# A change to a kernel

A Trainium2 kernel in raw Bass. Each change is traced through the code before it is run; then its result is given, and at the end why.

## The inputs

The reference program's inputs, by name, type and shape:

~~~text
x: float32 [8, 256, 1024]
itok_B_0_2: int32 [8]
condB_thresholds: float32 [8]
condB_deltas: float32 [8]
condB_zeropoints: float32 [8]
itok_B_3_7: int32 [8]
L0_cond_W: float32 [1024, 1024]
L0_cond_lora_A: float32 [5, 1024, 32]
L0_cond_lora_B_w: float32 [1024, 32]
L2_cond_weight: float32 [8, 1024, 1024]
L3_cond_A: float32 [8, 1024, 16]
L3_cond_B: float32 [8, 16, 1024]
~~~

## The kernel

This version passes the check below. Parts that the changes do not touch are left out, as marked.

~~~python
from contextlib import ExitStack
import concourse.bass as bass
import numpy as np
from concourse import mybir
ALU = mybir.AluOpType
ACT = mybir.ActivationFunctionType
F32 = mybir.dt.float32
F32R = mybir.dt.float32r
F8 = mybir.dt.float8e5
I8 = mybir.dt.int8
I32 = mybir.dt.int32
P = 128
B, S, D = 8, 256, 1024
T = D // P
BW = T * S
HW = BW // 2
CW = BW // 4
HALF = T // 2
QUAD = 32
R0 = 32
R3 = 16
G = 8
TOP_LEVEL = 63.0
ROUND = 12582912.0
# ... lines 25 to 31 stand in the diff
LAST_ORDER = (0, 3, 1, 2)
UNITS = ((0, 0, HW), (0, HW, HW)) + tuple((b, 0, BW) for b in range(1, B - 1))\
    + tuple((B - 1, first * S, (end - first) * S) for first, end in zip(PARTS, PARTS[1:]))
LAST = len(UNITS) - len(PARTS) + 1
# ... lines 36 to 42 stand in the diff
        def ps(name, shape):
            return ctx.enter_context(nc.psum_tensor(name, shape, F32))
        def sem(name):
# ... lines 46 to 52 stand in the diff
        x2 = sb("x2", [P, SLOTS, BW], F32)
        quant = sb("quant", [P, BW], F32)
        magnitude = sb("magnitude", [P, BW], F32)
        cand = sb("cand", [P, CANDS, BW], F32)
        mask = sb("mask", [P, MASKS, BW], F8)
        x3 = sb("x3", [P, BW], F32)
# ... lines 59 to 86 stand in the diff
        l2_ps = ps("l2_ps", [P, 2, CW])
        l3_ps = ps("l3_ps", [P, CW])
        bx_ps = ps("bx_ps", [P, CW])
        ids_loaded = sem("ids_loaded")
        params_loaded = sem("params_loaded")
        b0_loaded = sem("b0_loaded")
        w0_loaded = [sem(f"w0_loaded{o}") for o in range(T)]
        x_loaded = [sem(f"x_loaded{h}") for h in range(2)]
# ... lines 95 to 101 stand in the diff
        ident_zeroed = sem("ident_zeroed")
        ident_ready = sem("ident_ready")
        sums_zeroed = sem("sums_zeroed")
        sums_ready = sem("sums_ready")
        fold_ready = sem("fold_ready")
        param_step = sem("param_step")
# ... lines 108 to 110 left out
        w0_split_done = sem("w0_split_done")
        b0_hi_done = sem("b0_hi_done")
# ... lines 113 to 118 left out
        low_parts_done = sem("low_parts_done")
        low_sum_done = sem("low_sum_done")
# ... lines 121 to 130 left out
        x2_done = sem("x2_done")
        l2_done = sem("l2_done")
        x3_done = sem("x3_done")
        a3_hi_done = sem("a3_hi_done")
        a3_split_done = sem("a3_split_done")
        bx_done = sem("bx_done")
        bx_parts_done = sem("bx_parts_done")
        bx_sum_done = sem("bx_sum_done")
# ... lines 139 to 143 left out
        def units_of(b):
            return [u for u, unit in enumerate(UNITS) if unit[0] == b]
        def x2_count(b):
            return units_of(b)[-1] + 1
        def x2_unit(u):
            b, first, n = UNITS[u]
            return x2[:, b % SLOTS, first:first + n]
        def l2_bank(b, q):
            if b == B - 1:
                return l0_ps[:, q // 2, (q % 2) * CW:(q % 2 + 1) * CW]
            return l2_ps[:, q % 2, :]
        def l3_bank(b, q):
            if b == B - 1:
                return l0_ps[:, q // 2, (q % 2) * CW:(q % 2 + 1) * CW]
            return (l3_ps[:, :], l2_ps[:, 0, :], l2_ps[:, 1, :], bx_ps[:, :])[q]
# ... lines 159 to 169 stand in the diff
        def x_pieces(b, h):
            return 2 * b + h + 3
        def w0_pieces(n):
            return n + 2
        block = ctx.enter_context(nc.Block())
        @block.sync
        def _(sp):
            def load_x(b):
                for h in range(2):
                    cols = slice(h * HW, (h + 1) * HW)
                    sp.dma_start(x_raw[:, cols], x[b, :, cols]).then_inc(x_loaded[h], 16)
            def load_a0(b):
                label = sp.value_load(label_ids[0:1, b:b + 1], min_val=0, max_val=a0.shape[0] - 1)
# ... lines 183 to 216 stand in the diff
                    sp.wait_ge(x_split_done, x_pieces(b - 1, 1))
                else:
                    sp.wait_ge(x_added, 16 * (b - ADDED))
                sp.wait_ge(low_done, b)
                load_x(b)
                load_a0(b)
            def store(b, q):
                if b < B - 1:
                    sp.wait_ge(out_done, b * 4 + q + 1)
                elif q == 3:
                    sp.wait_ge(last_out_done, 1)
                else:
                    sp.wait_ge(out_done, b * 4 + q + 1)
                sp.dma_start(out[b, q], x3[:, q * CW:(q + 1) * CW]).then_inc(out_stored[q], 16)
            sp.dma_start(x_raw[:, 0:CW], x[0, :, 0:CW]).then_inc(x_quarter_loaded, 16)
            sp.dma_start(w0_stage(0)[:, 0:CW], w0[0, :, 0:CW]).then_inc(w0_half_loaded, 16)
            sp.dma_start(x_raw[:, CW:HW], x[0, :, CW:HW]).then_inc(x_loaded[0], 16)
            sp.dma_start(w0_stage(0)[:, CW:2 * CW], w0[0, :, CW:2 * CW]).then_inc(w0_loaded[0], 16)
            sp.dma_start(x_raw[:, HW:BW], x[0, :, HW:BW]).then_inc(x_loaded[1], 16)
            sp.dma_start(label_ids[:, :], labels.rearrange("(a n) -> a n", a=1)).then_inc(ids_loaded, 16)
            sp.dma_start(adapter_ids[:, :], adapters.rearrange("(a n) -> a n", a=1)).then_inc(ids_loaded, 16)
            for n in range(1, 5):
                load_w0(n)
# ... lines 240 to 246 stand in the diff
                  .then_inc(params_loaded, 16)
            load_w0(6)
# ... lines 249 to 273 stand in the diff
        def _(pool):
            pool.memset(ident[:, :], 0.0).then_inc(ident_zeroed, 1)
            pool.wait_ge(ident_zeroed, 1)
            pool.affine_select(out=ident[:, :], in_=ident[:, :], compare_op=ALU.not_equal, fill=1.0,
                               base=0, pattern=[[-1, P]], channel_multiplier=1).then_inc(ident_ready, 1)
            pool.memset(low_sum[:, :], 0.0).then_inc(sums_zeroed, 1)
            pool.memset(bx_sum[:, :], 0.0).then_inc(sums_zeroed, 1)
# ... lines 281 to 296 stand in the diff
                act.wait_ge(diag_added, n + 1)
                act.activation(w0_hi[:, ORDER[n], :], w0_stage(n), ACT.Copy).then_inc(w0_hi_done, 1)
            def split_first_w0(h):
# ... lines 300 to 304 left out
                act.activation(w0_hi[:, 0, cols], w0_stage(0)[:, cols], ACT.Copy).then_inc(w0_hi_done, 1)
            def split_first_x(h):
                cols = slice(h * CW, (h + 1) * CW)
                act.wait_ge((x_quarter_loaded, x_loaded[0], x_loaded[1], x_loaded[1])[h], 16)
                act.activation(x_hi[:, 0, cols], x_raw[:, cols], ACT.Copy).then_inc(x_hi_done, 1)
            def split_x(b, h):
                cols = slice(h * HW, (h + 1) * HW)
# ... lines 312 to 314 left out
                act.activation(x_hi[:, b % 2, cols], x_raw[:, cols], ACT.Copy).then_inc(x_hi_done, 1)
            def negate_x(b, h):
                cols = slice(h * HW, (h + 1) * HW)
                act.wait_ge(x_hi_done, x_pieces(b, h))
                act.activation(x_lo[:, b % 2, cols], x_hi[:, b % 2, cols].bitcast(F32), ACT.Copy, scale=-1.0)\
                   .then_inc(x_neg_done, 1)
            def split_batch(b):
                split_x(b, 0)
                split_x(b, 1)
                if b >= ADDED:
                    negate_x(b, 0)
# ... lines 326 to 334 stand in the diff
                    act.wait_ge(l0_done, 2 * (b - 1))
                act.activation(low_split[:, b % 2, :], bx_ps[:, S:2 * S], ACT.Copy).then_inc(low_hi_done, 1)
            def drain_l0(b, h):
                act.wait_ge(l0_done, 2 * b + h + 1)
                if b >= SLOTS:
                    act.wait_ge(x3_done, 4 * (b - SLOTS) + 4)
                act.activation(x2[:, b % SLOTS, h * HW:(h + 1) * HW], l0_ps[:, h, :], ACT.Copy).then_inc(x0_done, 1)
            def split_a3(b):
# ... lines 343 to 354 stand in the diff
                else:
                    act.wait_ge(bx_done, b + 1)
# ... lines 357 to 362 stand in the diff
                if u > 0:
                    act.wait_ge(merged, (u - 1) * G + 1)
                    act.wait_ge(masked, u * (G - 1))
                act.activation(magnitude[:, 0:n], x2_unit(u), ACT.Abs).then_inc(mag_done, 1)
            def candidate(u, j):
                b, first, n = UNITS[u]
                c = u * G + j
                k = G - 1 - j
                if j == 0:
# ... lines 372 to 377 stand in the diff
                n = UNITS[u][2]
                m = u * (G - 1) + j - 1
                k = G - 1 - j
                if m >= MASKS:
                    before, i = divmod(m - MASKS, G - 1)
                    act.wait_ge(merged, before * G + i + 2)
                act.activation(mask[:, m % MASKS, 0:n], magnitude[:, 0:n], ACT.Relu, bias=thr_bias[:, k:k + 1],
                               scale=STEEP, saturate=False).then_inc(masked, 1)
            def between(u, j):
                s = UNITS[u][0]
                if u == 0:
                    if j == 1:
                        split_batch(1)
# ... lines 391 to 393 left out
                    if j == 5:
                        split_x(2, 0)
                        low_rank_hi(1)
# ... lines 397 to 401 left out
                elif u == 1:
                    if j == 1:
                        drain_l0(1, 0)
                    if j == 4:
                        drain_l0(1, 1)
# ... lines 407 to 433 stand in the diff
                    if j == 6:
                        split_bx(s - 1)
            def quantise(u):
                candidate(u, 0)
                take_magnitude(u)
                candidate(u, 1)
# ... lines 440 to 450 stand in the diff
            split_first_x(2)
            split_first_x(3)
# ... lines 453 to 459 stand in the diff
            split_w0(6)
            split_w0(7)
            drain_l0(0, 0)
            act.wait_ge(param_step, 6)
            for u in range(len(UNITS)):
# ... lines 465 to 467 left out
            act.wait_ge(l3_done, 4 * (B - 1) + LAST_ORDER.index(3) + 1)
            act.activation(x3[:, 3 * CW:4 * CW], l3_bank(B - 1, 3), ACT.Copy).then_inc(last_out_done, 1)
        @block.vector
        def _(dve):
            def add_diag(n):
# ... lines 473 to 478 left out
                dve.tensor_tensor(d, d, ident[:, :], ALU.add).then_inc(diag_added, 1)
            def split_w0(n):
                o = ORDER[n]
                dve.wait_ge(w0_hi_done, w0_pieces(n))
                dve.tensor_tensor(w0_lo[:, o, :], w0_stage(n), w0_hi[:, o, :].bitcast(F32),
                                  ALU.subtract).then_inc(w0_split_done, 1)
            def split_first_w0(h):
                cols = slice(h * CW, (h + 1) * CW)
                dve.wait_ge(w0_hi_done, h + 1)
                dve.tensor_tensor(w0_lo[:, 0, cols], w0_stage(0)[:, cols], w0_hi[:, 0, cols].bitcast(F32),
                                  ALU.subtract).then_inc(w0_split_done, 1)
            def split_first_x(h):
                cols = slice(h * CW, (h + 1) * CW)
                dve.wait_ge(x_hi_done, h + 1)
                dve.tensor_tensor(x_lo[:, 0, cols], x_raw[:, cols], x_hi[:, 0, cols].bitcast(F32),
                                  ALU.subtract).then_inc(x_split_done, 1)
            def split_x(b, h):
                cols = slice(h * HW, (h + 1) * HW)
                dve.wait_ge(x_hi_done, x_pieces(b, h))
                dve.tensor_tensor(x_lo[:, b % 2, cols], x_raw[:, cols], x_hi[:, b % 2, cols].bitcast(F32),
                                  ALU.subtract).then_inc(x_split_done, 1)
            def low_rank_lo(b):
                rows = slice(3 * QUAD, 4 * QUAD)
                dve.wait_ge(low_hi_done, b + 1)
                dve.tensor_tensor(low_split[rows, b % 2, :], bx_ps[rows, S:2 * S], low_split[rows, b % 2, :].bitcast(F32),
# ... lines 504 to 525 stand in the diff
                k = G - 1 - j
                t = cand[:, c % CANDS, 0:n]
                dve.wait_ge(rounded, c + 1)
                dve.tensor_scalar(t, t, -ROUND, delta[:, k:k + 1], ALU.add, ALU.mult).then_inc(scaled, 1)
            def clip(u, j):
                n = UNITS[u][2]
                c = u * G + j
                k = G - 1 - j
                t = cand[:, c % CANDS, 0:n]
                dve.wait_ge(scaled, c + 1)
                dve.tensor_scalar(t, t, lower[:, k:k + 1], upper[:, k:k + 1], ALU.max, ALU.min).then_inc(clipped, 1)
            def merge(u, j):
                n = UNITS[u][2]
                c = u * G + j
                y = quant[:, 0:n]
                t = cand[:, c % CANDS, 0:n]
                dve.wait_ge(clipped, c + 1)
                if j == 0:
                    dve.wait_ge(mag_done, u + 1)
                    if u > 0:
                        dve.wait_ge(x2_done, u)
                    dve.scalar_tensor_tensor(y, magnitude[:, 0:n], sorted_thr[:, G - 1:G], t, ALU.is_gt, ALU.mult)\
                        .then_inc(merged, 1)
                else:
                    m = u * (G - 1) + j - 1
# ... lines 551 to 553 left out
            def between(u, j):
                s = UNITS[u][0]
# ... lines 556 to 561 left out
                elif u == 1:
                    if j == 5:
                        low_rank_lo(2)
                elif s < B - 1:
# ... lines 566 to 579 left out
                elif u == LAST:
# ... lines 581 to 584 left out
                elif u == LAST + 1:
# ... lines 586 to 590 left out
            def quantise(u):
                scale(u, 0)
                clip(u, 0)
                for j in range(G):
                    if j + 1 < G:
                        scale(u, j + 1)
                    merge(u, j)
                    if j + 1 < G:
                        clip(u, j + 1)
                    between(u, j)
                dve.wait_ge(merged, (u + 1) * G)
                dve.tensor_tensor(x2_unit(u), x2_unit(u), quant[:, 0:UNITS[u][2]], ALU.add).then_inc(x2_done, 1)
# ... lines 603 to 613 stand in the diff
            split_first_w0(0)
            split_first_x(1)
# ... lines 616 to 624 left out
            split_w0(3)
            split_w0(4)
# ... lines 627 to 644 stand in the diff
            split_w0(6)
            split_w0(7)
            dve.wait_ge(param_step, 6)
            dve.wait_ge(marks_ready, 2)
            for u in range(len(UNITS)):
# ... lines 650 to 657 left out
            for q in LAST_ORDER:
# ... lines 659 to 661 left out
        def _(pe):
            def main0(b, o):
                h = o // HALF
                dst = l0_ps[:, h, (o % HALF) * S:(o % HALF + 1) * S]
# ... lines 666 to 668 left out
                parts = ((0, 2), (2, 4), (4, 6), (6, 8)) if b == 0 and o == 0 else ((0, 4), (4, 8))
                for first, end in parts:
# ... lines 671 to 673 left out
                    elif b == 0:
                        pe.wait_ge(w0_hi_done, w0_pieces(n))
                    elif o == 0 and b < ADDED:
                        pe.wait_ge(x_split_done, x_pieces(b, first // HALF))
                    elif o == 0:
                        pe.wait_ge(x_added, 16 * (b - ADDED + 1))
                    for w, v in ((w0_hi, x_hi), (w0_hi, x_lo), (w0_lo, x_hi)):
                        if b == 0 and w is w0_lo:
                            pe.wait_ge(w0_split_done, w0_pieces(n) if o > 0 or first >= HALF else 1)
                        for k in range(first, end):
                            nc.tensor.matmul(dst, w[:, o, k * P:(k + 1) * P], v[:, b % 2, k * S:(k + 1) * S],
                                             start=(o % 2 == 0 and v is x_hi and w is w0_hi and k == 0), stop=False)
            def close0(b, o):
                h = o // HALF
                dst = l0_ps[:, h, (o % HALF) * S:(o % HALF + 1) * S]
# ... lines 689 to 692 left out
                last = nc.tensor.matmul(dst, b0_split[:, o * P:(o + 1) * P], low_split[:, b % 2, :], start=False,
                                        stop=(o % 2 == 1))
                if o in (HALF - 1, T - 1):
                    last.then_inc(l0_done, 1)
            def low_rank0(b, after):
# ... lines 698 to 704 left out
                for k in range(T):
                    rows = slice(k % 4 * QUAD, (k % 4 + 1) * QUAD)
                    last = nc.tensor.matmul(bx_ps[rows, 0:S], a0_raw[:, k, :], x_raw[:, k * S:(k + 1) * S],
                                            start=(k < 4), stop=(k >= 4))
                last.then_inc(low_done, 1)
# ... lines 710 to 716 stand in the diff
                o = ORDER[i]
                if i == 0 and 0 < b < 3:
# ... lines 719 to 722 left out
                else:
# ... lines 724 to 726 left out
                        sum_low(b)
                    if i == HALF - 1:
# ... lines 729 to 765 stand in the diff
                    pe.wait_ge(low_split_done, min(b + 4, B))
                    if b == B - 1:
                        pe.wait_ge(out_done, 4 * b)
                pe.wait_ge(x3_done, b * 4 + q + 1)
                n = 4 if b < B - 1 else 2
# ... lines 771 to 783 stand in the diff
                    pe.wait_ge(bx_split_done, b + 1)
                    pe.wait_ge(a3_split_done, b + 1)
                on_x3 = b == B - 1 and q == 3
                for i in range(2):
                    o = 2 * q + i
                    last = nc.tensor.matmul(l3_bank(b, q)[:, i * S:(i + 1) * S], a3_split[:, o * P:(o + 1) * P],
                                            bx_split[:, :], start=not on_x3, stop=not on_x3 or i == 1)
                last.then_inc(l3_done, 1)
            def layer3_pair(b, q):
                if q == 0:
                    pe.wait_ge(bx_split_done, b + 1)
                    pe.wait_ge(a3_split_done, b + 1)
                for i in range(2):
                    for side in range(2):
                        o = 2 * (q + side) + i
                        rows = slice(side * P // 2, (side + 1) * P // 2)
                        last = nc.tensor.matmul(l3_bank(b, q + side)[:, i * S:(i + 1) * S],
                                                a3_split[rows, o * P:(o + 1) * P], bx_split[rows, :],
                                                start=True, stop=True)
                        if i == 1:
                            last.then_inc(l3_done, 1)
            pe.wait_ge(ident_ready, 1)
            for i in range(WARM):
                nc.tensor.matmul(l3_ps[:, 0:P], ident[:, :], ident[:, :], start=True, stop=True)
# ... lines 808 to 840 left out
            for i in range(2):
                nc.tensor.matmul(l3_bank(B - 1, 3)[:, i * S:(i + 1) * S], ident[:, :],
                                 x3[:, (T - 2 + i) * S:(T - 1 + i) * S], start=(i == 0), stop=False)
            for q in LAST_ORDER:
                layer3(B - 1, q)
def kernel(x, itok_B_0_2, condB_thresholds, condB_deltas, condB_zeropoints, itok_B_3_7, L0_cond_W,
           L0_cond_lora_A, L0_cond_lora_B_w, L2_cond_weight, L3_cond_A, L3_cond_B):
    import concourse.bacc as bacc
    from concourse.bass_utils import run_bass_kernel_spmd
    def tiles_of_weights(w):
        w = np.asarray(w)
        lead = w.shape[:-2]
        n = len(lead)
        w = w.reshape(*lead, T, P, T, P)
# ... lines 855 to 861 stand in the diff
        "x": x.reshape(B, S, T, P).transpose(0, 3, 2, 1).reshape(B, P, BW),
        "labels": np.asarray(itok_B_0_2),
        "adapters": np.asarray(itok_B_3_7),
        "thresholds": np.asarray(condB_thresholds),
        "deltas": np.asarray(condB_deltas),
        "zeropoints": np.asarray(condB_zeropoints),
# ... lines 868 to 875 stand in the diff
    nc = bacc.Bacc("TRN2", target_bir_lowering=False, num_devices=1, dynamic_dma_scratch_size=1024)
    args = [nc.dram_tensor(name, a.shape, mybir.dt.from_np(a.dtype), kind="ExternalInput").ap()
            for name, a in arrays.items()]
    out = nc.dram_tensor("out", (B, 4, P, CW), F32, kind="ExternalOutput").ap()
    build(nc, *args, out)
    got = run_bass_kernel_spmd(nc, [arrays], core_ids=[0]).results[0]["out"]
    return np.ascontiguousarray(got.reshape(B, 4, P, 2, S).transpose(0, 4, 1, 3, 2)).reshape(B, S, D)
~~~

## The check

Each version is built for the chip and then run in the instruction-level simulator with its race detector on. The run must end, and the outputs must be finite and agree with the reference within bounds. A version can fail by a data race, a semaphore race, a deadlock, NaN or inf, wrong values, a read of memory that it has not written, or a refusal by the build. The simulator fills memory that was never written with NaN and refuses most reads of bytes that still belong to an earlier tile. The race detector takes semaphore waits and drains, with what follows from them, as order. Queue order serves between TensorE's matmuls and transposes, except in the row-tile case below; on another engine it does not order a compute instruction's write after an earlier compute instruction's read, whatever the distance. It also counts as data races, when nothing orders them, two engines on one PSUM bank and 32-partition quadrant, reads included; two matmuls from different row tiles of one tiling mode into one bank and quadrant; and two Pool instructions in which different Q7 cores both read or both write the same 16 partitions, the cores being counted from each operand's start partition. A wait on an engine's compute instruction covers its earlier compute instructions. Most reads of SBUF or PSUM bytes last written under another tensor's name are refused, padding included.

## Change 1, to the kernel above

~~~diff
--- before.py
+++ after.py
@@ -25,7 +25,13 @@
 CANDS = 3
 MASKS = 2
 SLOTS = 2
-CHUNKS = 3
+EDGE = 3
+SPLIT = B - 1
+EW = EDGE * P
+EX = EDGE * S
+RING = 5
+RAW = 3
+HALVES = 4
 STEEP = 2.0 ** 60
 PARTS = (0, 4, 6, 8)
 WARM = 14
@@ -36,7 +42,7 @@
 ORDER = (0, 2, 1, 3, 4, 6, 5, 7)
 AHEAD = (22, 29, 36, 43, 50, 57, 64, 64)
 ADDED = 2
-def build(nc, x, labels, adapters, thresholds, deltas, zeropoints, w0, a0, b0, w2, b3, a3, out):
+def build(nc, x, labels, adapters, thresholds, deltas, zeropoints, w0, a0, b0, w2, b3, b3_wide, a3, out):
     with ExitStack() as ctx:
         def sb(name, shape, dt):
             return ctx.enter_context(nc.sbuf_tensor(name, shape, dt))
@@ -46,7 +52,12 @@
             return ctx.enter_context(nc.semaphore(name))
         w0_hi = sb("w0_hi", [P, T, T * P], F32R)
         w0_lo = sb("w0_lo", [P, T, T * P], F32R)
-        w2_sb = sb("w2_sb", [P, CHUNKS, 2, T * P], F32)
+        w2_sb = sb("w2_sb", [P, RING, T * P - EW], F32)
+        w2_edge = sb("w2_edge", [P, RAW, EW], F32)
+        w2_hi = sb("w2_hi", [P, HALVES, EW], F32R)
+        w2_lo = sb("w2_lo", [P, HALVES, EW], F32R)
+        x2_hi = sb("x2_hi", [P, EX], F32R)
+        x2_lo = sb("x2_lo", [P, EX], F32R)
         x_raw = sb("x_raw", [P, BW], F32)
         x_hi = sb("x_hi", [P, 2, BW], F32R)
         x_lo = sb("x_lo", [P, 2, BW], F32R)
@@ -59,28 +70,24 @@
         a0_raw = sb("a0_raw", [P, T, R0], F32)
         b0_split = sb("b0_split", [P, D], F32R)
         low_split = sb("low_split", [P, 2, S], F32R)
-        low_parts = sb("low_parts", [P, S], F32)
-        b3_sb = sb("b3_sb", [P, T, 2 * QUAD], F32)
-        bx_parts = sb("bx_parts", [P, S], F32)
-        a3_raw = sb("a3_raw", [P, D], F32)
+        parts = sb("parts", [P, S], F32)
+        b3_sb = sb("b3_sb", [P, T * QUAD], F32)
         a3_split = sb("a3_split", [P, D], F32R)
         bx_split = sb("bx_split", [P, S], F32R)
         ident = sb("ident", [P, P], F32)
-        fold = sb("fold", [P, QUAD], F32)
         low_sum = sb("low_sum", [P, P], F32)
         bx_sum = sb("bx_sum", [P, P], F32)
-        table_warmup = sb("table_warmup", [P, 1], F32)
         thr = sb("thr", [P, G], F32)
         delta = sb("delta", [P, G], F32)
         zp = sb("zp", [P, G], F32)
         sorted_thr = sb("sorted_thr", [P, G], F32)
         thr_bias = sb("thr_bias", [P, G], F32)
         inv_delta = sb("inv_delta", [P, G], F32)
-        top = sb("top", [P, G], F32)
         lower = sb("lower", [P, G], F32)
         upper = sb("upper", [P, G], F32)
-        not_bx_hi = sb("not_bx_hi", [P, 1], F32)
-        not_a3_hi = sb("not_a3_hi", [P, 1], F32)
+        marks = sb("marks", [P, 2], F32)
+        not_bx_hi = marks[:, 0:1]
+        not_a3_hi = marks[:, 1:2]
         label_ids = sb("label_ids", [1, B], I32)
         adapter_ids = sb("adapter_ids", [1, B], I32)
         l0_ps = ps("l0_ps", [P, 2, HW])
@@ -95,7 +102,14 @@
         x_quarter_loaded = sem("x_quarter_loaded")
         w0_half_loaded = sem("w0_half_loaded")
         a0_loaded = sem("a0_loaded")
-        w2_loaded = [sem(f"w2_loaded{q}") for q in range(4)]
+        w2_loaded = [sem(f"w2_loaded{o}") for o in range(T)]
+        w2_edge_loaded = [sem(f"w2_edge_loaded{o}") for o in range(T)]
+        w2_used = sem("w2_used")
+        w2_hi_done = sem("w2_hi_done")
+        w2_neg_done = sem("w2_neg_done")
+        w2_added = sem("w2_added")
+        x2_hi_done = sem("x2_hi_done")
+        x2_split_done = sem("x2_split_done")
         b3_loaded = sem("b3_loaded")
         a3_loaded = sem("a3_loaded")
         out_stored = [sem(f"out_stored{q}") for q in range(4)]
@@ -159,11 +173,31 @@
         def bx_whole(b):
             return bx_ps[:, S:2 * S] if b < B - 1 else bx_ps[:, 0:S]
         def w0_stage(n):
-            return w2_sb[:, n // 2 % CHUNKS, n % 2, :]
+            return cand[:, (n // 2 + 1) % CANDS, n % 2 * T * P:(n % 2 + 1) * T * P]
         def w2_tile(b, o):
-            if b == B - 1 and o >= T - 2:
-                return x_raw[:, (o % 2) * T * P:(o % 2 + 1) * T * P]
-            return w2_sb[:, (4 * b + o // 2) % CHUNKS, o % 2, :]
+            if b == B - 1 and o >= RING:
+                return cand[:, o - RING, HW + EW:BW]
+            return w2_sb[:, (T * b + o) % RING, :]
+        def edge_tile(b, o):
+            if b == B - 1 and o >= RING:
+                return cand[:, o - RING, HW:HW + EW]
+            if b == B - 1:
+                return x_raw[:, o * EW:(o + 1) * EW]
+            return w2_edge[:, (T * b + o) % RAW, :]
+        def w2_block(b, o, k):
+            if k < EDGE:
+                return edge_tile(b, o)[:, k * P:(k + 1) * P]
+            return w2_tile(b, o)[:, (k - EDGE) * P:(k - EDGE + 1) * P]
+        def hi_tile(b, o):
+            return w2_hi[:, (T * b + o) % HALVES, :]
+        def lo_tile(b, o):
+            return w2_lo[:, (T * b + o) % HALVES, :]
+        def a3_raw(b):
+            return x3[:, HW:BW] if b < B - 1 else quant[:, HW:BW]
+        def b3_tile(b, k, w):
+            m = b3_sb[:, :] if b < B - 1 else magnitude[:, HW:HW + T * 2 * QUAD]
+            return m[:, k * w:(k + 1) * w]
+        fold = parts[:, 0:QUAD]
         def x0_halves(u):
             b, first, n = UNITS[u]
             return 2 * b + (first + n + HW - 1) // HW
@@ -183,34 +217,49 @@
                 sp.dma_start(a0_raw[:, :, :].rearrange("p k r -> p (k r)"),
                              a0[bass.ds(label, 1)].rearrange("l p w -> p (l w)")).then_inc(a0_loaded, 16)
             def load_w0(n):
-                if n >= 2 * CHUNKS:
-                    sp.wait_ge(w0_split_done, w0_pieces(n - 2 * CHUNKS))
+                if n >= 2 * CANDS:
+                    sp.wait_ge(w0_split_done, w0_pieces(n - 2 * CANDS))
                 sp.dma_start(w0_stage(n), w0[ORDER[n]]).then_inc(w0_loaded[n], 16)
             def adapter_of(b):
                 return sp.value_load(adapter_ids[0:1, b:b + 1], min_val=0, max_val=b3.shape[0] - 1)
-            def load_w2(b, q, adapter):
-                c = 4 * b + q
-                if b == B - 1 and q == 3:
+            def load_w2(b, o, adapter):
+                n = T * b + o
+                if b == B - 1 and o >= RING:
+                    sp.wait_ge(x2_done, LAST)
+                elif n >= RING:
+                    sp.wait_ge(w2_used, n - RING + 1)
+                sp.dma_start(w2_tile(b, o), w2[bass.ds(adapter, 1), o, :, EW:T * P].rearrange("l p w -> p (l w)"))\
+                  .then_inc(w2_loaded[o], 16)
+            def load_edge(b, o, adapter):
+                n = T * b + o
+                if b == B - 1 and o >= RING:
+                    sp.wait_ge(x2_done, LAST)
+                elif b == B - 1:
                     sp.wait_ge(x_added, 16 * (b - ADDED + 1))
                     sp.wait_ge(low_done, B)
-                    dst = x_raw[:, :]
-                else:
-                    if c < CHUNKS:
-                        sp.wait_ge(w0_split_done, w0_pieces((7, 3, 5)[q]))
-                    else:
-                        sp.wait_ge(l2_done, c - CHUNKS + 1)
-                    dst = w2_sb[:, c % CHUNKS, :, :].rearrange("p o w -> p (o w)")
-                sp.dma_start(dst, w2[bass.ds(adapter, 1), q].rearrange("l p o w -> p (l o) w")
-                             .rearrange("p o w -> p (o w)")).then_inc(w2_loaded[q], 16)
-            def load_adapter(b, adapter):
+                elif n >= RAW:
+                    sp.wait_ge(w2_added, 16 * (n - RAW + 1))
+                sp.dma_start(edge_tile(b, o), w2[bass.ds(adapter, 1), o, :, 0:EW].rearrange("l p w -> p (l w)"))\
+                  .then_inc(w2_edge_loaded[o], 16)
+            def load_b3(b, adapter):
+                if b < B - 1:
+                    if b > 0:
+                        sp.wait_ge(bx_done, b)
+                    dst, src = b3_sb[:, :], b3
+                else:
+                    sp.wait_ge(x2_done, LAST)
+                    dst, src = magnitude[:, HW:HW + T * 2 * QUAD], b3_wide
+                sp.dma_start(dst, src[bass.ds(adapter, 1)].rearrange("l p w -> p (l w)"))\
+                  .then_inc(b3_loaded, 16)
+            def load_a3(b, adapter):
                 if b == 0:
                     sp.wait_ge(b0_split_done, 1)
-                else:
-                    sp.wait_ge(bx_done, b)
-                    sp.wait_ge(a3_split_done, b)
-                sp.dma_start(b3_sb[:, :, :].rearrange("p k r -> p (k r)"),
-                             b3[bass.ds(adapter, 1)].rearrange("l p w -> p (l w)")).then_inc(b3_loaded, 16)
-                sp.dma_start(a3_raw[:, :], a3[bass.ds(adapter, 1)].rearrange("l r w -> r (l w)"))\
+                elif b < B - 1:
+                    sp.wait_ge(out_stored[2], 16 * b)
+                    sp.wait_ge(out_stored[3], 16 * b)
+                else:
+                    sp.wait_ge(x2_done, LAST)
+                sp.dma_start(a3_raw(b), a3[bass.ds(adapter, 1)].rearrange("l r w -> r (l w)"))\
                   .then_inc(a3_loaded, 16)
             def load_batch(b):
                 if b <= ADDED:
@@ -240,7 +289,7 @@
             sp.wait_ge(ids_loaded, 2 * 16)
             load_a0(0)
             for q in range(4):
-                sp.dma_start(a3_raw[q * QUAD:(q + 1) * QUAD, :], b0).then_inc(b0_loaded, 16)
+                sp.dma_start(a3_raw(0)[q * QUAD:(q + 1) * QUAD, :], b0).then_inc(b0_loaded, 16)
             load_w0(5)
             for dst, src in ((thr, thresholds), (delta, deltas), (zp, zeropoints)):
                 sp.dma_start(dst[:, :], src.rearrange("(a n) -> a n", a=1).to_broadcast([P, G]))\
@@ -249,25 +298,47 @@
             load_w0(7)
             load_batch(1)
             adapter = adapter_of(0)
-            for q in (1, 2, 0):
-                load_w2(0, q, adapter)
-            load_adapter(0, adapter)
+            for o in range(RING):
+                load_w2(0, o, adapter)
+                if o < RAW:
+                    load_edge(0, o, adapter)
+            load_b3(0, adapter)
+            load_a3(0, adapter)
             load_batch(2)
             load_batch(3)
-            for s in range(1, B + 1):
-                if s < B:
-                    load_w2(s - 1, 3, adapter)
-                if s < B:
-                    adapter = adapter_of(s)
-                    for q in range(3):
-                        load_w2(s, q, adapter)
-                        if q == 1 and s + 3 < B:
+            for o in range(RAW, T - 1):
+                load_edge(0, o, adapter)
+            for s in range(1, B):
+                for o in range(RING, T):
+                    load_w2(s - 1, o, adapter)
+                load_edge(s - 1, T - 1, adapter)
+                adapter = adapter_of(s)
+                if s < B - 1:
+                    for o in range(RING):
+                        load_w2(s, o, adapter)
+                        if o == 1 and s + 3 < B:
                             load_batch(s + 3)
-                    if s == B - 1:
-                        load_w2(s, 3, adapter)
-                    load_adapter(s, adapter)
-                for q in range(4) if s < B else LAST_ORDER:
+                        if o < RAW:
+                            load_edge(s, o, adapter)
+                    for o in range(RAW, T - 1):
+                        load_edge(s, o, adapter)
+                else:
+                    for o in range(RING):
+                        load_edge(s, o, adapter)
+                    load_w2(s, 0, adapter)
+                    for o in range(RING, T):
+                        load_w2(s, o, adapter)
+                        load_edge(s, o, adapter)
+                    load_a3(s, adapter)
+                    for o in range(1, RING):
+                        load_w2(s, o, adapter)
+                load_b3(s, adapter)
+                for q in range(4):
                     store(s - 1, q)
+                if s < B - 1:
+                    load_a3(s, adapter)
+            for q in LAST_ORDER:
+                store(B - 1, q)
             for q in range(4):
                 sp.wait_ge(out_stored[q], 16 * B)
         @block.gpsimd
@@ -281,16 +352,28 @@
             pool.wait_ge(sums_zeroed, 2)
             pool.wait_ge(fold_ready, 1)
             pool.tensor_copy(low_sum[:, 0:2 * QUAD].rearrange("p (q r) -> p q r", q=2),
-                             fold[:, :].unsqueeze(1).to_broadcast([P, 2, QUAD])).then_inc(sums_ready, 1)
-            pool.tensor_copy(low_sum[:, 3 * QUAD:4 * QUAD], fold[:, :]).then_inc(sums_ready, 1)
+                             fold.unsqueeze(1).to_broadcast([P, 2, QUAD])).then_inc(sums_ready, 1)
+            pool.tensor_copy(low_sum[:, 3 * QUAD:4 * QUAD], fold).then_inc(sums_ready, 1)
             for half in range(2):
                 pool.tensor_copy(bx_sum[:, half * P // 2:half * P // 2 + 3 * R3].rearrange("p (q r) -> p q r", q=3),
                                  fold[:, 0:R3].unsqueeze(1).to_broadcast([P, 3, R3])).then_inc(sums_ready, 1)
             def add_x(b):
                 pool.wait_ge(x_neg_done, 2 * (b - ADDED + 1))
                 pool.dma_start(x_lo[:, b % 2, :], x_raw[:, :], accum_op=ALU.add).then_inc(x_added, 16)
-            for b in range(ADDED, B):
-                add_x(b)
+            def add_w2(b, o):
+                pool.wait_ge(w2_neg_done, T * b + o + 1)
+                pool.dma_start(lo_tile(b, o), edge_tile(b, o), accum_op=ALU.add).then_inc(w2_added, 16)
+            add_x(2)
+            for o in range(HALVES):
+                add_w2(0, o)
+            for s in range(1, B):
+                if s + 2 < B:
+                    add_x(s + 2)
+                for o in range(HALVES, T):
+                    add_w2(s - 1, o)
+                if s < SPLIT:
+                    for o in range(HALVES):
+                        add_w2(s, o)
         @block.scalar
         def _(act):
             def split_w0(n):
@@ -326,9 +409,13 @@
                     negate_x(b, 1)
             def drain_low(b):
                 act.wait_ge(low_done, b + 1)
-                if b > 0:
+                if b == 0:
+                    act.wait_ge(sums_ready, 4)
+                else:
                     act.wait_ge(low_sum_done, b)
-                act.activation(low_parts[:, :], bx_ps[:, 0:S], ACT.Copy).then_inc(low_parts_done, 1)
+                if b > 3:
+                    act.wait_ge(bx_sum_done, b - 3)
+                act.activation(parts[:, :], bx_ps[:, 0:S], ACT.Copy).then_inc(low_parts_done, 1)
             def low_rank_hi(b):
                 act.wait_ge(low_sum_done, b + 1)
                 if b > 1:
@@ -343,12 +430,13 @@
                 act.wait_ge(a3_loaded, (b + 1) * 16)
                 if b > 0:
                     act.wait_ge(l3_done, 4 * b)
-                act.activation(a3_split[:, :], a3_raw[:, :], ACT.Copy).then_inc(a3_hi_done, 1)
+                act.activation(a3_split[:, :], a3_raw(b), ACT.Copy).then_inc(a3_hi_done, 1)
             def drain_bx(b):
                 act.wait_ge(bx_done, b + 1)
+                act.wait_ge(low_sum_done, min(b + 4, B))
                 if b > 0:
                     act.wait_ge(bx_sum_done, b)
-                act.activation(bx_parts[:, :], bx_ps[:, 0:S], ACT.Copy).then_inc(bx_parts_done, 1)
+                act.activation(parts[:, :], bx_ps[:, 0:S], ACT.Copy).then_inc(bx_parts_done, 1)
             def split_bx(b):
                 if b < B - 1:
                     act.wait_ge(bx_sum_done, b + 1)
@@ -357,6 +445,19 @@
                 if b > 0:
                     act.wait_ge(l3_done, 4 * b)
                 act.activation(bx_split[:, :], bx_whole(b), ACT.Copy).then_inc(bx_hi_done, 1)
+            def split_w2(b, o):
+                n = T * b + o
+                act.wait_ge(w2_edge_loaded[o], (b + 1) * 16)
+                if n >= HALVES:
+                    act.wait_ge(l2_done, n - HALVES + 1)
+                act.activation(hi_tile(b, o), edge_tile(b, o), ACT.Copy).then_inc(w2_hi_done, 1)
+                act.wait_ge(w2_hi_done, n + 1)
+                act.activation(lo_tile(b, o), hi_tile(b, o).bitcast(F32), ACT.Copy, scale=-1.0).then_inc(w2_neg_done, 1)
+            def split_x2(b):
+                act.wait_ge(x2_done, x2_count(b))
+                if b > 0:
+                    act.wait_ge(l2_done, T * b)
+                act.activation(x2_hi[:, :], x2[:, b % SLOTS, 0:EX], ACT.Copy).then_inc(x2_hi_done, 1)
             def take_magnitude(u):
                 b, first, n = UNITS[u]
                 act.wait_ge(x0_done, x0_halves(u))
@@ -372,6 +473,8 @@
                     act.wait_ge(x0_done, x0_halves(u))
                 if c >= CANDS:
                     act.wait_ge(merged, c - CANDS + 1)
+                elif c < 2:
+                    act.wait_ge(w0_split_done, w0_pieces(4 + 2 * c))
                 act.activation(cand[:, c % CANDS, 0:n], x2_unit(u), ACT.Identity, bias=ROUND,
                                scale=inv_delta[:, k:k + 1]).then_inc(rounded, 1)
             def test(u, j):
@@ -407,27 +510,45 @@
                         drain_low(2)
                     if j == 5:
                         low_rank_hi(2)
+                    if j >= 4:
+                        split_w2(0, j - 4)
                 elif s < B - 1:
-                    if j == 1 and s + 2 < B:
-                        split_batch(s + 2)
-                    if j == 3:
+                    if j == 1:
+                        split_x2(s - 1)
+                        if s + 2 < B:
+                            split_batch(s + 2)
+                    if j == 2:
+                        split_w2(s - 1, 4)
+                        split_w2(s - 1, 5)
                         split_a3(s - 1)
                         if s + 2 < B:
                             drain_low(s + 2)
-                    if j == 4 and s + 2 < B:
-                        low_rank_hi(s + 2)
+                    if j == 4:
+                        split_w2(s - 1, 7)
+                        if s + 2 < B:
+                            low_rank_hi(s + 2)
+                    if j == 5 and s < SPLIT:
+                        split_w2(s, 0)
+                        split_w2(s, 1)
                     if j == 6:
                         drain_l0(s + 1, 0)
+                        if s < SPLIT:
+                            split_w2(s, 2)
+                            split_w2(s, 3)
                     if j == 7:
                         drain_bx(s - 1)
                         split_bx(s - 1)
                         if s + 1 < B - 1:
                             drain_l0(s + 1, 1)
                 elif u == LAST:
+                    if j == 1:
+                        split_x2(s - 1)
                     if j == 2:
                         split_a3(s - 1)
                     if j == 3:
                         drain_l0(s, 1)
+                    if j >= 4:
+                        split_w2(s - 1, j)
                 elif u == LAST + 2:
                     if j == 5:
                         drain_bx(s - 1)
@@ -440,11 +561,13 @@
                 act.wait_ge(mag_done, u + 1)
                 for j in range(1, G):
                     test(u, j)
+                    if j == 4 and 0 < UNITS[u][0] < B - 1:
+                        split_w2(UNITS[u][0] - 1, 6)
                     if j + 1 < G:
                         candidate(u, j + 1)
                     between(u, j)
             act.wait_ge(ident_ready, 1)
-            act.activation(table_warmup[:, :], ident[:, 0:1], ACT.Abs)
+            act.activation(quant[:, 0:1], ident[:, 0:1], ACT.Abs)
             for h in range(2):
                 split_first_x(h)
                 split_first_w0(h)
@@ -453,7 +576,7 @@
             for n in range(1, 5):
                 split_w0(n)
             act.wait_ge(b0_loaded, 4 * 16)
-            act.activation(b0_split[:, :], a3_raw[:, :], ACT.Copy, scale=0.5).then_inc(b0_hi_done, 1)
+            act.activation(b0_split[:, :], a3_raw(0), ACT.Copy, scale=0.5).then_inc(b0_hi_done, 1)
             drain_low(0)
             split_w0(5)
             low_rank_hi(0)
@@ -504,22 +627,26 @@
                                   ALU.subtract).then_inc(low_split_done, 1)
             def split_a3(b):
                 dve.wait_ge(a3_hi_done, b + 1)
-                dve.scalar_tensor_tensor(a3_split[:, :], a3_split[:, :].bitcast(F32), not_a3_hi[:, 0:1], a3_raw[:, :],
+                dve.scalar_tensor_tensor(a3_split[:, :], a3_split[:, :].bitcast(F32), not_a3_hi, a3_raw(b),
                                          ALU.mult, ALU.add).then_inc(a3_split_done, 1)
             def split_bx(b):
                 dve.wait_ge(bx_hi_done, b + 1)
-                dve.scalar_tensor_tensor(bx_split[:, :], bx_split[:, :].bitcast(F32), not_bx_hi[:, 0:1], bx_whole(b),
+                dve.scalar_tensor_tensor(bx_split[:, :], bx_split[:, :].bitcast(F32), not_bx_hi, bx_whole(b),
                                          ALU.mult, ALU.add).then_inc(bx_split_done, 1)
             def drain_l2(b, q):
                 cols = slice(q * CW, (q + 1) * CW)
                 if b > 0:
                     dve.wait_ge(out_stored[q], 16 * b)
-                dve.wait_ge(l2_done, b * 4 + q + 1)
+                dve.wait_ge(l2_done, T * b + 2 * q + 2)
                 dve.tensor_tensor(x3[:, cols], l2_bank(b, q), x2[:, b % SLOTS, cols], ALU.add).then_inc(x3_done, 1)
             def finish(b, q):
                 cols = slice(q * CW, (q + 1) * CW)
                 dve.wait_ge(l3_done, b * 4 + (q if b < B - 1 else LAST_ORDER.index(q)) + 1)
                 dve.tensor_tensor(x3[:, cols], l3_bank(b, q), x3[:, cols], ALU.add).then_inc(out_done, 1)
+            def split_x2(b):
+                dve.wait_ge(x2_hi_done, b + 1)
+                dve.tensor_tensor(x2_lo[:, :], x2[:, b % SLOTS, 0:EX], x2_hi[:, :].bitcast(F32),
+                                  ALU.subtract).then_inc(x2_split_done, 1)
             def scale(u, j):
                 n = UNITS[u][2]
                 c = u * G + j
@@ -603,11 +730,13 @@
                 if 0 < UNITS[u][0] < B - 1:
                     for q in range(4):
                         finish(UNITS[u][0] - 1, q)
+                if UNITS[u][0] < SPLIT and u > 0:
+                    split_x2(UNITS[u][0])
             dve.wait_ge(ident_ready, 1)
             for mark, low in ((not_bx_hi, slice(QUAD, 2 * QUAD)), (not_a3_hi, slice(R3, 2 * R3))):
-                dve.tensor_reduce(mark[:, :], ident[:, :].rearrange("p (g c) -> p g c", g=2)[:, :, low],
+                dve.tensor_reduce(mark, ident[:, :].rearrange("p (g c) -> p g c", g=2)[:, :, low],
                                   mybir.AxisListType.XY, ALU.add, negate=True).then_inc(marks_ready, 1)
-            dve.tensor_reduce(fold[:, :], ident[:, :].rearrange("p (g r) -> p r g", g=4),
+            dve.tensor_reduce(fold, ident[:, :].rearrange("p (g r) -> p r g", g=4),
                               mybir.AxisListType.X, ALU.add).then_inc(fold_ready, 1)
             split_first_x(0)
             add_diag(0)
@@ -627,18 +756,18 @@
             add_diag(5)
             rows = slice(QUAD, 2 * QUAD)
             dve.wait_ge(b0_hi_done, 1)
-            dve.scalar_tensor_tensor(b0_split[rows, :], a3_raw[rows, :], 0.5,
+            dve.scalar_tensor_tensor(b0_split[rows, :], a3_raw(0)[rows, :], 0.5,
                                      b0_split[rows, :].bitcast(F32), ALU.mult, ALU.subtract).then_inc(b0_split_done, 1)
             dve.wait_ge(params_loaded, 3 * 16)
             dve.max(sorted_thr[:, :], thr[:, :]).then_inc(param_step, 1)
             dve.reciprocal(inv_delta[:, :], delta[:, :]).then_inc(param_step, 1)
-            dve.tensor_scalar(top[:, :], zp[:, :], -1.0, TOP_LEVEL, ALU.mult, ALU.add).then_inc(param_step, 1)
+            dve.tensor_scalar(upper[:, :], zp[:, :], -1.0, TOP_LEVEL, ALU.mult, ALU.add).then_inc(param_step, 1)
             dve.scalar_tensor_tensor(lower[:, :], zp[:, :], -1.0, delta[:, :], ALU.mult, ALU.mult)\
                 .then_inc(param_step, 1)
             add_diag(6)
             split_w0(5)
             dve.wait_ge(param_step, 3)
-            dve.tensor_tensor(upper[:, :], top[:, :], delta[:, :], ALU.mult).then_inc(param_step, 1)
+            dve.tensor_tensor(upper[:, :], upper[:, :], delta[:, :], ALU.mult).then_inc(param_step, 1)
             dve.tensor_scalar(thr_bias[:, :], sorted_thr[:, :], -STEEP, None, ALU.mult).then_inc(param_step, 1)
             low_rank_lo(0)
             add_diag(7)
@@ -710,7 +839,7 @@
             def sum_low(b):
                 pe.wait_ge(sums_ready, 4)
                 pe.wait_ge(low_parts_done, b + 1)
-                nc.tensor.matmul(bx_ps[:, S:2 * S], low_sum[:, :], low_parts[:, :], start=True, stop=True)\
+                nc.tensor.matmul(bx_ps[:, S:2 * S], low_sum[:, :], parts[:, :], start=True, stop=True)\
                   .then_inc(low_sum_done, 1)
             def tile0(n):
                 b, i = divmod(n, T)
@@ -729,37 +858,51 @@
                         for done in ORDER[:HALF]:
                             close0(b, done)
             def layer2(b, q):
-                pe.wait_ge(w2_loaded[q], (b + 1) * 16)
                 if q == 0:
                     pe.wait_ge(x2_done, x2_count(b))
                     if b > 0:
                         pe.wait_ge(out_done, 4 * b - 1)
-                else:
-                    if q > 1:
-                        pe.wait_ge(x3_done, b * 4 + q - 1)
+                elif q > 1:
+                    pe.wait_ge(x3_done, b * 4 + q - 1)
                 for i in range(2):
                     o = 2 * q + i
-                    for k in range(T):
-                        last = nc.tensor.matmul(l2_bank(b, q)[:, i * S:(i + 1) * S], w2_tile(b, o)[:, k * P:(k + 1) * P],
-                                                x2[:, b % SLOTS, k * S:(k + 1) * S], start=(k == 0), stop=(k == T - 1))
-                last.then_inc(l2_done, 1)
+                    pe.wait_ge(w2_loaded[o], (b + 1) * 16)
+                    for k in range(EDGE, T):
+                        last = nc.tensor.matmul(l2_bank(b, q)[:, i * S:(i + 1) * S], w2_block(b, o, k),
+                                                x2[:, b % SLOTS, k * S:(k + 1) * S], start=(i == 0 and k == EDGE),
+                                                stop=False)
+                    last.then_inc(w2_used, 1)
+                if q == 0:
+                    pe.wait_ge(x2_split_done, b + 1)
+                for i in range(2):
+                    o = 2 * q + i
+                    pe.wait_ge(w2_added, 16 * (T * b + o + 1))
+                    hi = hi_tile(b, o)
+                    lo = lo_tile(b, o)
+                    for w, v in ((hi, x2_hi), (hi, x2_lo), (lo, x2_hi)):
+                        for k in range(EDGE):
+                            last = nc.tensor.matmul(l2_bank(b, q)[:, i * S:(i + 1) * S], w[:, k * P:(k + 1) * P],
+                                                    v[:, k * S:(k + 1) * S], start=False,
+                                                    stop=(i == 1 and w is lo and k == EDGE - 1))
+                    last.then_inc(l2_done, 1)
             def last_layer2(part, quarters=range(4)):
                 b = B - 1
                 if part == 0:
                     pe.wait_ge(x0_done, 2 * B)
                 pe.wait_ge(x2_done, LAST + part + 1)
                 for q in quarters:
-                    if part == 0:
-                        pe.wait_ge(w2_loaded[q], (b + 1) * 16)
                     for i in range(2):
                         o = 2 * q + i
+                        if part == 0:
+                            pe.wait_ge(w2_loaded[o], (b + 1) * 16)
+                            pe.wait_ge(w2_edge_loaded[o], (b + 1) * 16)
                         for k in range(PARTS[part], PARTS[part + 1]):
                             last = nc.tensor.matmul(l2_bank(b, q)[:, i * S:(i + 1) * S],
-                                                    w2_tile(b, o)[:, k * P:(k + 1) * P],
+                                                    w2_block(b, o, k),
                                                     x2[:, b % SLOTS, k * S:(k + 1) * S],
                                                     start=(i == 0 and k == 0), stop=(i == 1 and k == T - 1))
                     if part == len(PARTS) - 2:
-                        last.then_inc(l2_done, 1)
+                        last.then_inc(l2_done, 2)
             def low_rank3(b, q):
                 if q == 0:
                     pe.wait_ge(b3_loaded, (b + 1) * 16)
@@ -771,13 +914,13 @@
                 w = P // n
                 for k in (2 * q, 2 * q + 1):
                     rows = slice(k % n * w, (k % n + 1) * w)
-                    last = nc.tensor.matmul(bx_ps[rows, 0:S], b3_sb[:, k, 0:w], x3[:, k * S:(k + 1) * S],
+                    last = nc.tensor.matmul(bx_ps[rows, 0:S], b3_tile(b, k, w), x3[:, k * S:(k + 1) * S],
                                             start=(k < n), stop=(k >= T - n))
                 if q == 3:
                     last.then_inc(bx_done, 1)
             def sum_bx(b):
                 pe.wait_ge(bx_parts_done, b + 1)
-                nc.tensor.matmul(bx_ps[:, S:2 * S], bx_sum[:, :], bx_parts[:, :], start=True, stop=True)\
+                nc.tensor.matmul(bx_ps[:, S:2 * S], bx_sum[:, :], parts[:, :], start=True, stop=True)\
                   .then_inc(bx_sum_done, 1)
             def layer3(b, q):
                 if q == 0:
@@ -855,7 +998,7 @@
         return np.ascontiguousarray(w.transpose(*range(n), n, n + 3, n + 2, n + 1)).reshape(*lead, T, P, T * P)
     x = np.asarray(x)
     b3 = np.asarray(L3_cond_B).reshape(-1, R3, T, P).transpose(0, 3, 2, 1)
-    b3 = np.concatenate([b3] * 3 + [np.zeros_like(b3)], axis=3)
+    b3_wide = np.concatenate([b3] * 3 + [np.zeros_like(b3)], axis=3)
     a3 = np.asarray(L3_cond_A).transpose(0, 2, 1)
     a3 = np.concatenate(([a3] * 3 + [np.zeros_like(a3)]) * 2, axis=1)
     arrays = {
@@ -868,8 +1011,9 @@
         "w0": tiles_of_weights(L0_cond_W),
         "a0": np.asarray(L0_cond_lora_A).reshape(-1, T, P, R0).transpose(0, 2, 1, 3).reshape(-1, P, T * R0),
         "b0": np.asarray(L0_cond_lora_B_w).T,
-        "w2": tiles_of_weights(L2_cond_weight).reshape(-1, 4, 2, P, T * P).transpose(0, 1, 3, 2, 4),
-        "b3": b3.reshape(-1, P, T * 2 * QUAD),
+        "w2": tiles_of_weights(L2_cond_weight),
+        "b3": b3_wide[:, :, :, 0:QUAD].reshape(-1, P, T * QUAD),
+        "b3_wide": b3_wide.reshape(-1, P, T * 2 * QUAD),
         "a3": a3,
     }
     arrays = {name: np.ascontiguousarray(a) for name, a in arrays.items()}
~~~

### Trace

1. Hunks in order.
- Constants: `EDGE` 3, `SPLIT` 7, `EW` 384, `EX` 768, `RING` 5, `RAW` 3, `HALVES` 4.
- Buffers: `w2_sb` [P,5,640], new `w2_edge`, `w2_hi`, `w2_lo`, `x2_hi`, `x2_lo`; `parts` replaces `low_parts`, `bx_parts`, `fold`; `a3_raw`, `top`, `table_warmup` removed; `marks` merged.
- Semaphores: eight `w2_loaded`, eight `w2_edge_loaded`, `w2_used`, `w2_hi_done`, `w2_neg_done`, `w2_added`, `x2_hi_done`, `x2_split_done`.
- Helpers: `w0_stage` moves into `cand`; `a3_raw` into `x3` or `quant`; last-batch tiles into `cand`, `x_raw`, `magnitude`.
- SP: `load_w2`, `load_edge`, `load_b3`, `load_a3`, new order.
- Pool: `add_w2`, accumulating DMAs on `w2_added`.
- ACT: `split_w2`, `split_x2`, waits in `drain_low`, `drain_bx`, `candidate`; warm-up writes `quant[:, 0:1]`.
- DVE: `split_x2`, `drain_l2` count, in-place `upper`.
- PE: `layer2` in plain and split parts; `l2_done` counts 8 a batch.
- Host: `w2`, `b3`, `b3_wide` layouts.

2. Numbers. T=8, BW=2048, HW=1024, CW=512. `UNITS` has 2+6+3=11 entries, `LAST` = 11-4+1 = 8. Batch s in 1..6 is unit s+1; batch 7 is units 8, 9, 10.

3. Space per partition. Added: `w2_edge` 4608, `w2_hi` and `w2_lo` 12288, `x2_hi` and `x2_lo` 6144, sum 23040. Removed: `w2_sb` 24576 to 12800 (11776), one `parts` 1024, `b3_sb` 2048 to 1024 (1024), `a3_raw` 4096, `fold` 128, `top` 32, warm-up 4, sum 18084. Growth is 4956 bytes. Total: w0 65536, w2 group 35840, `x_raw` 8192, `x_hi` and `x_lo` 32768, `x2` 16384, `quant`, `magnitude`, `x3` 24576, `cand` 24576, `mask` 4096, `a0_raw` 1024, `b0_split` 4096, `low_split` 2048, `parts` 1024, `b3_sb` 1024, `a3_split` 4096, `bx_split` 1024, three [P,P] tiles 1536, seven [P,8] tiles 224, `marks` 8, ids 64: 228136. With the scratch of 1024 it is 229160 against 229376. Padding `marks` to 32 gives 229184, still under.

4. `w0_stage` in `cand`: n=0,1 slot 1; n=2,3 slot 2; n=4,5 slot 0; n=6,7 slot 1. `load_w0(6)` waits `w0_split_done` >= 2, the two halves of n=0; n=7 waits 3, which is n=1. `candidate` c=0 writes slot 0 columns 0:1024, the n=4 stage, and waits `w0_pieces(4)`=6. c=1 writes slot 1, the n=6 stage, and waits 8. c=2 writes the n=2 stage, an earlier DVE instruction covered by the wait of 8. Full-width writes start at unit 2, after `merged` waits on DVE instructions later than `split_w0(7)`. These hold.

5. Warm-up `act.activation(quant[:, 0:1], ...)` carries no increment. The first DVE write of `quant` is `merge(0,0)`, behind `dve.wait_ge(mag_done, u + 1)`, which covers earlier ACT instructions. Closed by that wait.

6. `parts`. `fold` is read by four Pool copies; `drain_low(0)` waits `sums_ready` 4. `drain_low(b)` for b=4 runs in s=2 and waits `bx_sum_done` 1, whose `drain_bx(0)` came at s=1, j=7. `drain_bx(0)` waits `low_sum_done` 4; `drain_low(3)` came at s=1, j=2. Whether PE issues `sum_low(3)` in time lies in lines 808 to 840, left out.

7. `upper` in place: `dve.wait_ge(param_step, 3)` covers the third increment, the first write of `upper`. Ordered.

8. Are increments of `w2_added` ordered against its waits? `add_w2(b, o)` waits only `pool.wait_ge(w2_neg_done, T * b + o + 1)` and then issues `.then_inc(w2_added, 16)`. Pool holds no wait on `w2_added`. Order between DMA n and DMA n+1 can only come through `w2_neg_done` n+2.
- `split_w2(0,0)` at u=1, j=4 raises `w2_neg_done` to 1, and DMA 0 is issued.
- `split_w2(0,1)` at j=5 waits `w2_edge_loaded[1]` 16. `load_edge(0,1)` has n=1 < `RAW`, so no wait. n=1 < `HALVES`, so no `l2_done` wait. It raises 2, and DMA 1 is issued with nothing tied to the completion of DMA 0.
- n=2 is the same. n=3 needs `load_edge(0,3)`, which waits `w2_added` 16; n=4 needs 32 and `l2_done` 1.
- In the middle, s=1, j=2 runs `split_w2(0,4)` and `split_w2(0,5)` back to back; j=5 runs (1,0) and (1,1) back to back. For n=8 the waits are `w2_added` 96 (n=5) and `l2_done` 5; for n=9, 112 (n=6) and `l2_done` 6. Neither ties DMA 9 to DMA 8.
- Last trip: n=52..55 at unit 8, j=4..7; n=55 is tied only to 16·53 (n=52).

9. The waiters are `sp.wait_ge(w2_added, 16 * (n - RAW + 1))` and `pe.wait_ge(w2_added, 16 * (T * b + o + 1))`, one value per DMA. The Trainium skill, DMA: Bandwidth & Descriptors, states that each of the 16 engines posts its own +1, that two DMAs in flight on one semaphore can fill each other's count, and that one queue does not order their completion. So the value 16 awaited by `load_edge(0,3)` can be met by a mix from DMAs 0, 1 and 2. Likewise PE's wait for 144 can be met by parts of DMA 9. No semaphore edge separates them on any schedule. This is a wait that different increments can meet. Its consequence is that `load_edge(0,3)` overwrites `w2_edge` slot 0 while DMA 0 may still read it, and PE may read `lo_tile` unfinished.

10. Contrast `x_added`: `add_x(3)` needs `x_neg_done` 4, which needs the batch 3 load, and `load_batch(3)` waits `x_added` 16·(3-2)=16. One DMA is in flight at a time there, so that semaphore is unambiguous; `w2_added` has no such chain.

11. Per-tile load semaphores. `w2_loaded[o]` for batch b+1 is issued after `w2_used` n-4, with n=8(b+1)+o, which covers tile 8b+o+3, past PE's wait for batch b. Unambiguous.

12. `layer2` flags. `start` is set only for i=0, k=3, clearing the bank's bits; the i=1 columns 256:512 are then overwritten at k=3 and accumulated after. `l2_done` rises 2 per quarter, matching `T * b + 2 * q + 2`; the last batch adds 2 per quarter, ending at 64.

13. `a3_raw(b)` in `x3[:, HW:BW]`. `load_a3(s)` waits `out_stored[2]` and `[3]` at 16s. `drain_l2(s, 2)` later overwrites these columns; `split_a3` on DVE reads them. The DVE order is in lines 566 to 579, left out. `load_a3(0)` waits `b0_split_done` 1.

14. Last batch. Tiles 5..7 use `cand[:, o-5, 1024:2048]`, after `x2_done` 8, when unit 7 has ended; units 8..10 use at most 1024 columns of `cand`, `quant` and `magnitude`. Edges 0..4 fill `x_raw` up to 1920 of 2048, after `x_added` 96 and `low_done` 8. `b3_tile` with w=64 spans 512 columns, and w=32 spans 256. Disjoint.

15. Deadlock. SP's `load_edge(0,3..6)` waits 16, 32, 48, 64, from DMAs 0..3, split at u=1, with n=3 needing only the first. `load_w2(0,5)` waits `w2_used` 1 from `layer2(0,0)`. No cycle appears on the printed lines.

16. Weighing. The build should fit, narrowly, by step 3. The first fault on the printed lines is step 9: `w2_added` carries unordered DMAs from n=0 and 1 onward, and its first waiter asks for 16. The detector is expected to report this at the semaphore; the same gap could surface as a data race on `w2_edge` or `w2_lo`. The unseen orders of steps 6 and 13 come later and are only possible. The forecast is a semaphore race.

Verdict before the run: it fails with a semaphore race (chance of passing: 10 in 100).

### Result

The version failed with a semaphore race.

~~~text
SemaphoreRace: Pool (I-1242) increments semaphore 135:w2_added from 16 to 32 and is not ordered after SP (I-6388)'s wait for it >= 16, which can be met by Pool (I-1240) (incremented it to 16) and also by this update: on hardware the wait may pass after either.
~~~

## Trying a fix

Steps 8 and 9 found it: Pool I-1242 raises `w2_added` 16 to 32 unordered with SP I-6388's wait, met by I-1240. Four rotating semaphores separate live tiles. The last loads on `w2_loaded`, `w2_edge_loaded`, possibly `a3_loaded` and `b3_loaded`, repeat the slip; each is to wait for its predecessor's completion.

~~~diff
--- before.py
+++ after.py
@@ -108,5 +108,5 @@
         w2_hi_done = sem("w2_hi_done")
         w2_neg_done = sem("w2_neg_done")
-        w2_added = sem("w2_added")
+        w2_added = [sem(f"w2_added{i}") for i in range(HALVES)]
         x2_hi_done = sem("x2_hi_done")
         x2_split_done = sem("x2_split_done")
@@ -227,4 +227,5 @@
                 if b == B - 1 and o >= RING:
                     sp.wait_ge(x2_done, LAST)
+                    sp.wait_ge(w2_loaded[o], 16 * b)
                 elif n >= RING:
                     sp.wait_ge(w2_used, n - RING + 1)
@@ -235,9 +236,10 @@
                 if b == B - 1 and o >= RING:
                     sp.wait_ge(x2_done, LAST)
+                    sp.wait_ge(w2_edge_loaded[o], 16 * b)
                 elif b == B - 1:
                     sp.wait_ge(x_added, 16 * (b - ADDED + 1))
                     sp.wait_ge(low_done, B)
                 elif n >= RAW:
-                    sp.wait_ge(w2_added, 16 * (n - RAW + 1))
+                    sp.wait_ge(w2_added[(n - RAW) % HALVES], 16 * ((n - RAW) // HALVES + 1))
                 sp.dma_start(edge_tile(b, o), w2[bass.ds(adapter, 1), o, :, 0:EW].rearrange("l p w -> p (l w)"))\
                   .then_inc(w2_edge_loaded[o], 16)
@@ -249,4 +251,5 @@
                 else:
                     sp.wait_ge(x2_done, LAST)
+                    sp.wait_ge(b3_loaded, 16 * b)
                     dst, src = magnitude[:, HW:HW + T * 2 * QUAD], b3_wide
                 sp.dma_start(dst, src[bass.ds(adapter, 1)].rearrange("l p w -> p (l w)"))\
@@ -260,4 +263,5 @@
                 else:
                     sp.wait_ge(x2_done, LAST)
+                    sp.wait_ge(a3_loaded, 16 * b)
                 sp.dma_start(a3_raw(b), a3[bass.ds(adapter, 1)].rearrange("l r w -> r (l w)"))\
                   .then_inc(a3_loaded, 16)
@@ -363,5 +367,6 @@
             def add_w2(b, o):
                 pool.wait_ge(w2_neg_done, T * b + o + 1)
-                pool.dma_start(lo_tile(b, o), edge_tile(b, o), accum_op=ALU.add).then_inc(w2_added, 16)
+                pool.dma_start(lo_tile(b, o), edge_tile(b, o), accum_op=ALU.add)\
+                    .then_inc(w2_added[(T * b + o) % HALVES], 16)
             add_x(2)
             for o in range(HALVES):
@@ -877,5 +882,5 @@
                 for i in range(2):
                     o = 2 * q + i
-                    pe.wait_ge(w2_added, 16 * (T * b + o + 1))
+                    pe.wait_ge(w2_added[(T * b + o) % HALVES], 16 * ((T * b + o) // HALVES + 1))
                     hi = hi_tile(b, o)
                     lo = lo_tile(b, o)
~~~

Accumulation n+4 follows PE's wait for n through `l2_done` n+1, and SP's wait through the later edge load, so each rotating semaphore has one tile pending. The final-load waits name transfers already issued, so they add no deadlock cycle. Three more semaphores and no SBUF are needed. The left-out DVE order of `split_a3` and `drain_l2` on `x3`, and the PE order around `parts`, may still hide a race, but a pass is likelier. Chance of passing: 74 in 100.

The patched version passed the check.

The run confirms that four rotating semaphores clear the reported race; the patched version was not run on a chip. It cures the fault and keeps the accumulations overlapping. The added waits in `load_w2`, `load_edge`, `load_b3` and `load_a3` apply only to the last batch. They hold SP back until the previous batch's load on the same semaphore has landed, so those pairs of loads cannot overlap; no run tested them alone. The predecessor's completion is one way to close these places: a last load ordered after the consumer's wait for the earlier one would also be safe. The `b3_loaded` wait answers an order in left-out lines, marked "possibly".

## Why change 1 failed

The rule comes from the Trainium skill, DMA: Bandwidth & Descriptors: two DMAs in flight on one semaphore can fill each other's count, so a wait for less than their total can pass before the DMA it is meant for has landed; the page's advice is one semaphore per in-flight slot. Before the change no accumulation of w2 existed, and `x_added` was safe because the next load waited for the previous add. A chip could be harmed too (not run): `w2_edge` slot 0 could be overwritten while still being read.

The trace in hindsight. Steps 8 and 9 decided it. Step 3 miscounted: eight [P,8] tiles remain, not seven, so its totals are 32 bytes short (229192 with the scratch), which still fits. Step 11 is false for the last batch's tiles 5 to 7: `load_w2` waits there on `x2_done` at `LAST`, not on `w2_used`. The latest `w2_used` value that SP has waited for by then is 52, from `load_w2(7, 0)`, which covers only up to tile 3 of batch 6. Nothing printed orders these loads after PE's waits on `w2_loaded[5]` to `w2_loaded[7]` for batch 6, or after the loads that those waits count, so a second semaphore race is open there. Step 11 also skipped `w2_edge_loaded`, where ACT's wait for tile 7 is open in the same way. The message reports only `w2_added`; the patched version makes SP wait for the earlier load at each of these places. Steps 6 and 13 rested on left-out lines, and step 3 guessed at padding. The run shows that the build fitted. The patched version leaves the `parts` waits alone and adds a wait to `load_a3` for the last batch only, which speaks for steps 6 and 13, in the simulator only.

To carry over. When a change adds a stream of DMAs that count on one semaphore, check for each waited value that the next DMA cannot be issued before that wait has passed, or before the DMAs that the wait counts have completed. If it can, give each tile in flight its own semaphore, or add a wait that puts the next DMA after one of the two, or raise the waited value to the total of all the DMAs in flight on the semaphore, as the wait on `ids_loaded` does.
